# Transformer block with embedding convolution, multi-head attention and expert feed-forward

A Trainium2 kernel in raw Bass, and a series of changes to it. Each change is traced through the code, then its result is given.

The kernel embeds tokens through a one-hot matmul and a two-tap convolution, normalises them, runs eight attention steps (two batches of four head pairs), and ends with layer norms and expert feed-forward layers. PE works through a numbered list of items on three two-bank PSUM slots, while ACT takes exponentials and copies, DVE maxima and splits, Pool sums and scaling, and SP the transfers. Row maxima are taken ahead of the scores in 16 turns, one per step and query half, and reach the scores either through an extra matmul with max_rows_of or through a slot that ACT fills in advance from max_planes. The list FILLED names the units that use the filled slot. Counting semaphores such as filled, max_joined, rows_loaded, plane_loaded and filled_in order the engines and the SP transfers.

## The inputs

The reference program's inputs, by name, type and shape:

~~~text
x: int32 [2, 1024]
L0_tok_emb_table: float32 [125, 128]
L0_tok_conv_w: float32 [128, 4, 2]
L0_attn_Wq: float32 [512, 128]
L0_attn_Wk: float32 [512, 128]
L0_attn_Wv: float32 [512, 128]
L0_attn_Wo: float32 [128, 512]
L0_ffn_ln_g: float32 [128]
L0_ffn_ln_b: float32 [128]
L0_ffn_attn_w: float32 [128, 128]
L0_ffn_attn_b: float32 [128]
L0_ffn_gate_w: float32 [8, 128]
L0_ffn_fc1_w: float32 [8, 512, 128]
L0_ffn_fc1_b: float32 [8, 512]
L0_ffn_fc2_w: float32 [8, 128, 512]
L0_ffn_fc2_b: float32 [8, 128]
L0_ffn_next_w: float32 [128, 128]
L0_ffn_next_b: float32 [128]
~~~

## The kernel

This version passes the check below. Parts that the changes do not touch are left out, as marked.

~~~python
from contextlib import ExitStack
import concourse.bass as bass
from concourse import mybir
F32 = mybir.dt.float32
F32R = mybir.dt.float32r
I32 = mybir.dt.int32
ALU = mybir.AluOpType
ACT = mybir.ActivationFunctionType
AX = mybir.AxisListType
C = 128
B, S = 2, 1024
HEADS, D = 8, 64
PAIRS = HEADS // 2
STEPS = B * PAIRS
CHUNK = 128
NCH = B * S // CHUNK
KCH = S // CHUNK
GROUP = 4
NG = NCH // GROUP
E, HID = 8, 512
HC = HID // 128
DUOS = B * E // 2
TAPS = 2
EPS = 1e-5
SCALE = float(D) ** -0.5
BANK = 512
SLOTS = 3
UNITS = 2 * KCH
PARTS = KCH
TILES = KCH
CONV_BANK = (0, 1, 6, 7)
MAXES = [(v, qc, keys) for v in range(STEPS) for qc in range(KCH) for keys in range(2)]
AHEAD = 12
ROW_COUNT = 16 * 2 * GROUP
WARM_START = 7
IDS_BANK = (4, 5, 6, 7)
VOCAB_ROWS = 128
EARLY_EXPERTS, LATE_EXPERTS = range(4), range(4, E)
LATE_FEATURES = ("features",)
PROLOGUE = ([("k", 0), ("q", 0)] + [("max", *m) for m in MAXES[:6]] + [LATE_FEATURES]
            + [("max", *m) for m in MAXES[6:AHEAD]])
VALUES_BEHIND = {("q", 0): (0, 1), ("max", *MAXES[2]): (2, 3, 4, 5), ("max", *MAXES[5]): (6, 7),
                 ("max", *MAXES[7]): (8, 9, 10, 11), ("max", *MAXES[10]): (12, 13, 14, 15)}
EXP_TABLE_BEHIND = ("max", *MAXES[6])
FFN_ITEMS = {(STEPS - 1, 0): [("wo",)], (STEPS - 1, 3): [("nt",)], (STEPS - 1, 5): [("xa",)], (STEPS - 1, 6): [("last den", 0)]}
PREFILLED = (2, 4, 6)
UNFILLED = ((0, 2, 0), (STEPS - 1, 4, 0), (STEPS - 1, 4, 1))
def units_of(s, part):
    return [(s, 2 * (part % 4) + i, part // 4) for i in range(2)]
def beside_values(s, part):
    items = []
    if part == 0 and s + 1 < STEPS:
        items += [("k", s + 1), ("q", s + 1)]
    if part == 3 and s > 0:
        items.append(("den", s - 1))
    return items + FFN_ITEMS.get((s, part), [])
def part_items(s, part):
    maxes = [("max", *m) for m in MAXES[AHEAD + 2 * (s * PARTS + part):][:2]]
    items = maxes[:1]
    items += [("exp", *u) for u in units_of(s, part)] + maxes[1:]
    beside = beside_values(s, part)
    items += beside
    if part % 4 < 3:
        items.append(("fill", *units_of(s, part + 1)[0]))
    if s > 0 or part > 0:
        items += [("pv", *u) for u in units_of(*divmod(s * PARTS + part - 1, PARTS))]
    if part == 0 and s > 0:
        items.append(("o", s - 1, 1))
    if part == 4:
        items += [("o", s, 0)] * (s + 1 < STEPS) + [("inv", s - 1)] * (s > 0)
    if s == STEPS - 1 and part in (1, 2, 3):
        items.append(("norms", part))
    return items
def step_items(s):
    items = [item for part in range(PARTS) for item in part_items(s, part)]
    if s == STEPS - 1:
        items += [("join",)] + [("pv", *u) for u in units_of(s, PARTS - 1)] + [("hidden",), ("last den", 1)]
    return items
NO_SLOT = ("join", "hidden", "pv", "o", "inv", "norms", "fill")
def numbered(items, first):
    n = first
    for item in items:
        if item[0] in NO_SLOT:
            yield item, None
        else:
            yield item, n
            n += 1
STEP_ITEMS = [step_items(s) for s in range(STEPS)]
FIRST = [len(PROLOGUE)]
for items_of_step in STEP_ITEMS:
    FIRST.append(FIRST[-1] + len([i for i in items_of_step if i[0] not in NO_SLOT]))
ALL_ITEMS = PROLOGUE + [i for items_of_step in STEP_ITEMS for i in items_of_step if i[0] not in NO_SLOT]
FIRST_SLOT, LATE_SLOT, SUMS_SLOT = ((FIRST[-1] - 3 + i) % SLOTS for i in range(3))
def unit(s, kc, half):
    return s * UNITS + half * KCH + kc
WHOLE_SLOT = ("exp", "max", "k", "q")
FILLED = [item[1:] for n, item in enumerate(ALL_ITEMS)
          if item[0] == "exp" and item[2] in PREFILLED and item[1:] not in UNFILLED and ALL_ITEMS[n - SLOTS][0] in WHOLE_SLOT]
def filled_up_to(turn):
    return len([u for u in FILLED if 2 * u[0] + u[2] <= turn])
def tile_added(s, kc):
    return s // 2 * (KCH - 1) + (kc - 1 if kc > 1 else kc + 1)
def sums_made(s, half):
    return s // 2 * (KCH - 1) + (KCH - 3 if (s, half) == (STEPS - 1, 1) else KCH - 1)
def build(nc, x, tables, w_in, wo_in, small_in, next_b, fc_in, out):
    VOCAB = VOCAB_ROWS
    with ExitStack() as ctx:
        def sem(name):
            return ctx.enter_context(nc.semaphore(name))
        def sb(name, shape, dt=F32, scope=ctx):
            return scope.enter_context(nc.sbuf_tensor(name, shape, dt))
        slots = [ctx.enter_context(nc.psum_tensor(f"slot{i}", [128, 2 * BANK], F32)) for i in range(SLOTS)]
        acc_o = ctx.enter_context(nc.psum_tensor("acc_o", [128, 2 * BANK], F32))
        def bank(k):
            t = slots[k // 2] if k < 2 * SLOTS else acc_o
            return t[:, (k % 2) * BANK:(k % 2 + 1) * BANK]
# ... lines 117 to 139 left out
        with ExitStack() as att:
# ... lines 141 to 146 left out
            def operands(p, scope):
                return [sb(f"{name}{p}", [128, S], F32R, scope) for name in ("q_round", "q_rest", "k_round", "k_rest", "max_rows_of")]
            probs = [sb(f"probs{i}", [128, 2, BANK], F32, att) for i in range(TILES)]
            half_maxes = sb("half_maxes", [128, 2, KCH, 2], F32, att)
            maxes = sb("maxes", [128, 2, KCH], F32R, att)
            max_planes = [sb(f"max_plane{i}", [128, 2 * BANK], F32, att) for i in range(2)]
            minus_rows = sb("minus_rows", [128, CHUNK], F32R, att)
            odd_operands = operands(1, att)
            with ExitStack() as early:
                xR = sb("xR", [C, B * S], F32R, early)
                xL = sb("xL", [C, B * S], F32R, early)
                q_round, q_rest, k_round, k_rest, max_rows_of = zip(operands(0, early), odd_operands)
                wR = sb("wR", [C, 2, PAIRS, 2 * D], F32R, early)
                wL = sb("wL", [C, 2, PAIRS, 2 * D], F32R, early)
            fc_late = sb("fc_late", [128, E - len(EARLY_EXPERTS), 2, HC, C], F32, att)
            xaT = sb("xaT", [C, B * S], F32, att)
            h1n = sb("h1n", [128, KCH, C], F32, att)
            normed2 = sb("normed2", [128, KCH, C], F32, att)
            normT = sb("normT", [C, S], F32, att)
        wide = [t[:, :, :].rearrange("p h n -> p (h n)") for t in probs]
        hidT = [wide[i].rearrange("p (e r n) -> p e r n", e=2, r=HC) for i in range(2)]
        yT = [wide[2][:, i * 2 * CHUNK:(i + 1) * 2 * CHUNK] for i in range(2)]
        z_pre = [wide[2][:, (i + 2) * 2 * CHUNK:(i + 3) * 2 * CHUNK].rearrange("p (e c) -> p e c", e=2) for i in range(2)]
        z_act = [wide[3][:, i * 2 * CHUNK:(i + 1) * 2 * CHUNK].rearrange("p (e c) -> p e c", e=2) for i in range(2)]
        out_sb = [wide[3][:, (i + 2) * 2 * CHUNK:(i + 3) * 2 * CHUNK].rearrange("p (e c) -> p e c", e=2) for i in range(2)]
        flat = attn_out[:, :, :].rearrange("p s n -> p (s n)")
        h0 = flat[:, 0:NCH * C].rearrange("p (t c) -> p t c", c=C)
        x1 = flat[:, NCH * C:2 * NCH * C].rearrange("p (t c) -> p t c", c=C)
        PAD = 2 * NCH * C
        onehot = flat[:, PAD:PAD + B * (S + 1)].rearrange("p (b n) -> p b n", b=B)
        ids_rows = residual[0:NG, 0:GROUP, :].rearrange("p t c -> p (t c)")
        ids_whole, row_select = xL[0:NG, 0:BANK], xL[0:NG, BANK:BANK + NG]
        vflat = v_all[:, :, :, :].rearrange("p s k d -> p (s k d)")
        raw_w = vflat[:, 0:3 * PAIRS * C].rearrange("p (w r c) -> p w r c", w=3, c=C)
        embT, convT = tables_sb[:, 0:VOCAB], tables_sb[:, VOCAB:VOCAB + TAPS * C]
        fc_early = vflat[:, 0:len(EARLY_EXPERTS) * 2 * HC * C].rearrange("p (e w r c) -> p e w r c", w=2, r=HC, c=C)
        def expert(e):
            return fc_early[:, e] if e in EARLY_EXPERTS else fc_late[:, e - LATE_EXPERTS[0]]
        fc1_b_col = small[:, 2 * C:2 * C + E * HC]
        fc2_b_col = small[:, 2 * C + 32:2 * C + 40]
        g_col, b_col, attn_b_col = (small[:, 2 * C + 40 + i:2 * C + 41 + i] for i in range(3))
        attn_wT, next_wT = small[:, 0:C], small[:, C:2 * C]
        ids_loaded, tables_loaded, w_loaded = sem("ids_loaded"), sem("tables_loaded"), sem("w_loaded")
        small_loaded, wo_loaded, fc_loaded = sem("small_loaded"), sem("wo_loaded"), [sem("fc_loaded_early"), sem("fc_loaded_late")]
# ... lines 191 to 195 left out
        conv_filled, h0_made, residual_made = sem("conv_filled"), sem("h0_made"), sem("residual_made")
        xt_filled, x_rounded, x_rest = sem("xt_filled"), sem("x_rounded"), sem("x_rest")
        v_filled, v_sb = sem("v_filled"), sem("v_sb")
        x_stats, x_aggr, x_std, x_rstd, x_normed = (sem(n) for n in ("x_stats", "x_aggr", "x_std", "x_rstd", "x_normed"))
# ... lines 200 to 206 left out
        maxed = sem("maxed")
        max_joined = sem("max_joined")
        rows_loaded = sem("rows_loaded")
        rows_stored, plane_loaded, filled_in = sem("rows_stored"), sem("plane_loaded"), sem("filled_in")
        summed = [[sem(f"summed_{p}_{half}") for half in ("low", "high")] for p in ("even", "odd")]
# ... lines 212 to 230 left out
        def release(item):
# ... lines 232 to 240 left out
            if kind == "wo":
                return h1_made, 2
            if kind == "nt":
                return normT_made, 1
            if kind == "xa":
                return xa_made, 2
            return (inverted, STEPS + item[1]) if kind == "last den" else (den_copied, item[1] + 1)
        def head_rows(h):
            return slice(h * D, (h + 1) * D)
        last_pair = sums[STEPS % 2][0]
        duo_slots, late_slot = (slots[FIRST_SLOT], slots[SUMS_SLOT]), slots[LATE_SLOT]
        rows_dram = nc.dram_tensor("rows_scratch", [2, 2, BANK], F32, kind="Internal").ap()
        inv_dram = nc.dram_tensor("inv_scratch", [128, 2 * S // 128], F32, kind="Internal").ap()
        out_d = out.rearrange("b (j e p) c -> b j p e c", e=2, p=CHUNK)
        block = ctx.enter_context(nc.Block())
        @block.sync
        def _(sp):
            sp.dma_start(ids_rows.bitcast(I32), x.rearrange("b (g n) -> (b g) n", g=NG // B)).then_inc(ids_loaded, 16)
            sp.wait_ge(w_loaded, 48)
            sp.dma_start(small[:, :], small_in).then_inc(small_loaded, 16)
            sp.dma_start(next_b_row[:, :], next_b.rearrange("(a c) -> a c", a=1).partition_broadcast(128)
                         .rearrange("p a c -> p (a c)")).then_inc(small_loaded, 16)
            sp.dma_start(woT[:, :, :], wo_in).then_inc(wo_loaded, 16)
            def spread(s):
                sp.wait_ge(den_copied, s + 1)
                sp.dma_start(den_flat[:, :], den_sb[0:128:32, :]).then_inc(den_spread, 16)
                sp.wait_ge(inverted, s + 1)
                sp.dma_start(inv_dram[:, :], inv_flat[:, :]).then_inc(inv_stored, 16)
                sp.wait_ge(inv_stored, s * 16 + 16)
                if s > 0:
                    sp.wait_ge(normalised, s)
                for h in range(2):
                    sp.dma_start(inv_sb[h * D:(h + 1) * D, :],
                                 inv_dram[h * 64:(h + 1) * 64, :].rearrange("(a p) n -> a (p n)", a=1)
                                 .partition_broadcast(D).rearrange("p a n -> p (a n)")).then_inc(inv_loaded, 16)
            def max_rows(v, half):
                i = 2 * v + half
                if i > 0:
                    sp.wait_ge(max_joined, GROUP + i)
                if i > 0:
                    sp.wait_ge(rows_loaded, ROW_COUNT * i)
                for c in range(GROUP):
                    qc = half * GROUP + c
                    if i == 0:
                        sp.wait_ge(max_joined, c + 1)
                    for h in range(2):
                        sp.dma_start(max_rows_of[v % 2][h * D:h * D + 1, qc * CHUNK:(qc + 1) * CHUNK].bitcast(F32),
                                     maxes[:, h, qc:qc + 1].bitcast(F32)).then_inc(rows_loaded, 16)
                sp.wait_ge(rows_loaded, ROW_COUNT * (i + 1))
                if i > 1:
                    sp.wait_ge(plane_loaded, 16 * (i - 1))
                sp.dma_start(rows_dram[half], max_rows_of[v % 2][0:128:D, half * BANK:(half + 1) * BANK].bitcast(F32)).then_inc(rows_stored, 16)
                sp.wait_ge(rows_stored, 16 * i + 16)
                if i > 1:
                    sp.wait_ge(filled_in, filled_up_to(i - 2))
                sp.dma_start(max_planes[half][:, :], rows_dram[half:half + 1].rearrange("a h n -> a (h n)").partition_broadcast(128)
                             .rearrange("p a n -> p (a n)")).then_inc(plane_loaded, 16)
            def load_experts(which, loaded):
                for e in which:
                    sp.dma_start(expert(e), fc_in[e]).then_inc(loaded, 16)
            sp.wait_ge(pads_made, 1)
            max_rows(0, 0)
            early, late = list(EARLY_EXPERTS), list(LATE_EXPERTS)
            for s in range(STEPS):
                max_rows(s, 1)
                if s > 0:
                    spread(s - 1)
                if s + 1 < STEPS:
                    max_rows(s + 1, 0)
                if s == PAIRS:
                    sp.wait_ge(pv_done, unit(PAIRS, 0, 0))
                if s in (PAIRS, PAIRS + 1):
                    load_experts(early[s % PAIRS * 2:][:2], fc_loaded[0])
                elif s == STEPS - 2:
                    sp.wait_ge(split, 2 * STEPS)
                    load_experts(late[:2], fc_loaded[1])
            load_experts(late[2:], fc_loaded[1])
            for d in range(DUOS):
                if d < DUOS - 1:
                    sp.wait_ge(out_made, d + 1)
                else:
                    sp.wait_ge(last_out_made, 1)
                sp.dma_start(out_d[d // (DUOS // B), d % (DUOS // B)], out_sb[d % 2]).then_inc(out_stored[d % 2], 16)
# ... lines 324 to 326 left out
        def _(pe):
            def keep_warm(count, to):
                for _ in range(count):
                    pe.matmul(to[:, 0:128], ident[:, :], ident[:, :], start=True, stop=True)
            pe.wait_ge(consts_made, 1)
            keep_warm(WARM_START, bank(2))
            pe.wait_ge(ids_made, 1)
            for g in range(NG):
                pe.matmul(bank(IDS_BANK[g]), row_select[:, g:g + 1].broadcast_to([NG, 128]), ids_whole,
                          start=True, stop=True).then_inc(ids_spread, 1)
            pe.wait_ge(tables_loaded, 16)
            pe.matmul(bank(3)[:, 0:TAPS * C], embT, convT, start=True, stop=True).then_inc(folded_ready, 1)
            def conv(b):
                for g in range(b * NG // B, (b + 1) * NG // B):
                    pe.wait_ge(onehot_made, (g + 2) if b == 0 else NG + 1)
                    for j in range(GROUP):
                        c0 = (g * GROUP + j) * CHUNK - b * S
                        for t in range(TAPS):
                            last = pe.matmul(bank(CONV_BANK[g])[:, j * C:(j + 1) * C], onehot[:, b, c0 + t:c0 + t + CHUNK],
                                             folded[:, t * C:(t + 1) * C], start=(t == 0), stop=(t == TAPS - 1))
                    last.then_inc(conv_filled, 1)
            pe.wait_ge(folded_sb, 1)
            conv(0)
            conv(1)
            def x_to_features(g, to):
                for j in range(GROUP):
                    last = pe.transpose(to[:, j * CHUNK:(j + 1) * CHUNK], x1[:, g * GROUP + j, :], ident[:, :])
                return last
            def values(t):
                if t == 0:
                    pe.wait_ge(wv_rest, 1)
                    pe.wait_ge(h0_made, NG)
                elif t == KCH:
                    pe.wait_ge(x_rest, NG)
                if t >= 2:
                    pe.wait_ge(v_sb, t - 1)
                rows = slice(t * CHUNK, (t + 1) * CHUNK)
                for i, (xs, ws) in enumerate(((xR, wvR), (xL, wvR), (xR, wvL))):
                    last = pe.matmul(bank(6 + t % 2), xs[:, rows], ws[:, :], start=(i == 0), stop=(i == 2))
                last.then_inc(v_filled, 1)
            for g in range(NG // B):
                pe.wait_ge(x_normed, GROUP * (g + 1))
                x_to_features(g, bank(CONV_BANK[g])).then_inc(xt_filled, 1)
            def prep_item(item, slot):
                kind = item[0]
                if kind != "features":
                    v = item[1]
                    p = v % 2
                if kind in "qk":
                    w = "qk".index(kind)
                    for half in range(2):
                        if v == 0 and kind == "k":
                            pe.wait_ge(x_rest, half + 1)
                        cols = slice(v // PAIRS * S + half * BANK, v // PAIRS * S + (half + 1) * BANK)
                        for i, (ws, xs) in enumerate(((wR, xR), (wL, xR), (wR, xL))):
                            last = pe.matmul(slot[:, half * BANK:(half + 1) * BANK], ws[:, w, v % PAIRS, :], xs[:, cols],
                                             start=(i == 0), stop=(i == 2))
                elif kind == "features":
                    pe.wait_ge(x_late_normed, 1)
                    for g in range(NG // B, NG):
                        last = x_to_features(g, slot[:, g % (NG // B) * BANK:(g % (NG // B) + 1) * BANK])
                else:
                    _, _, qc, half = item
                    if qc == 0 and half == 0:
                        pe.wait_ge(rounded, 2 * v + 2)
                    for h in range(2):
                        last = pe.matmul(slot[:, h * BANK:(h + 1) * BANK],
                                         q_round[p][head_rows(h), qc * CHUNK:(qc + 1) * CHUNK],
                                         k_round[p][head_rows(h), half * BANK:(half + 1) * BANK], start=True, stop=True)
                last.then_inc(filled, 1)
            def wo_half(b, half, slot):
                for j in range(half * GROUP, (half + 1) * GROUP):
                    for r in range(PAIRS):
                        last = pe.matmul(slot[:, j * C:(j + 1) * C], attn_out[:, b * PAIRS + r, j * CHUNK:(j + 1) * CHUNK],
                                         woT[:, r, :], start=(r == 0), stop=(r == PAIRS - 1))
                return last
            def norm_transposed(b, slot):
                pe.wait_ge(n2_made, KCH * (b + 1))
                for j in range(KCH):
                    last = pe.transpose(slot[:, j * CHUNK:(j + 1) * CHUNK], normed2[:, j, :], ident[:, :])
                return last
            def xa_half(b, half, slot):
                cols = slice(half * BANK, (half + 1) * BANK)
                if half == 0:
                    pe.wait_ge(normT_made, b + 1)
                    pe.wait_ge(n1_made, KCH * (b + 1))
                pe.matmul(slot[:, cols], attn_wT, normT[:, cols], start=True, stop=False, skip_group_check=True)
                for j in range(half * GROUP, (half + 1) * GROUP):
                    last = pe.matmul(slot[:, j * CHUNK:(j + 1) * CHUNK], h1n[:, j, :], ident[:, :],
                                     start=False, stop=True, skip_group_check=True)
                return last
            def ffn_item(item, slot):
                kind = item[0]
                if kind == "wo":
# ... lines 421 to 423 left out
                    last = wo_half(0, 1, slot)
                elif kind == "nt":
                    last = norm_transposed(0, slot)
                else:
                    pe.wait_ge(small_loaded, 32)
                    xa_half(0, 0, slot)
                    last = xa_half(0, 1, slot)
                last.then_inc(filled, 1)
            def scores(item, slot):
                _, s, kc, half = item
                p, keys, cols = s % 2, slice(kc * CHUNK, (kc + 1) * CHUNK), slice(half * BANK, (half + 1) * BANK)
                if kc == 0 and half == 0:
                    pe.wait_ge(split, 2 * s + 2)
                terms = [(k_round[p], q_round[p]), (k_round[p], q_rest[p]), (k_rest[p], q_round[p])]
                ahead = item[1:] in FILLED
                if not ahead:
                    terms.append((minus_rows, max_rows_of[p]))
                for i, (ks, qs) in enumerate(terms):
                    if i == 3 and kc == 0:
                        pe.wait_ge(rows_loaded, ROW_COUNT * (2 * s + half + 1))
                    for h in range(2):
                        stationary = ks[head_rows(h), :] if i == 3 else ks[head_rows(h), keys]
                        last = pe.matmul(slot[:, h * BANK:(h + 1) * BANK], stationary, qs[head_rows(h), cols],
                                         start=(i == 0 and not ahead), stop=(i == len(terms) - 1), skip_group_check=ahead)
                last.then_inc(filled, 1)
            def weigh_values(item):
                _, s, kc, half = item
                cols = slice(half * BANK, (half + 1) * BANK)
                pe.wait_ge(exped, unit(s, kc, half) + 1)
                if kc == 0 and s > 0:
                    pe.wait_ge(o_copied, 2 * s - 1 + half)
                for h in range(2):
                    last = pe.matmul(acc_o[head_rows(h), cols], v_all[:, s, kc, head_rows(h)],
                                     probs[unit(s, kc, half) % TILES][:, h, :], start=(kc == 0), stop=(kc == KCH - 1))
                last.then_inc(pv_done, 1)
            def denominators(s, slot):
                for half in range(2):
                    pe.wait_ge(summed[s % 2][half], sums_made(s, half))
                for half in range(2):
                    for h in range(2):
                        quad = 32 * (2 * h + half)
                        last = pe.matmul(slot[quad:quad + 32, 0:BANK], ones[:, 0:32], sums[s % 2][half][:, h, :], start=True, stop=True)
                last.then_inc(filled, 1)
            def last_denominators(half, slot):
                s = STEPS - 1
                parts = [sums[s % 2][half]]
                pe.wait_ge(summed[s % 2][half], sums_made(s, half))
                if half == 1:
                    pe.wait_ge(joined, 1)
                    parts.append(last_pair)
                for h in range(2):
                    for i, part in enumerate(parts):
                        last = pe.matmul(slot[head_rows(h), 0:BANK], ones[:, :], part[:, h, :],
                                         start=(i == 0), stop=(i == len(parts) - 1))
                last.then_inc(filled, 1)
# ... lines 479 to 497 left out
            def second(d):
                pe.wait_ge(hid_made, 2 * HC * (d + 1))
                if d >= 2:
                    pe.wait_ge(z_biased, d - 1)
                for i in range(2):
                    e = d % (DUOS // B) * 2 + i
                    o = (d % 2) * BANK + i * CHUNK
                    for r in range(HC):
                        last = pe.matmul(acc_o[:, o:o + CHUNK], expert(e)[:, 1, r, :], hidT[d % 2][:, i, r, :],
                                         start=(r == 0), stop=(r == HC - 1))
                last.then_inc(y_filled, 1)
            def third(d):
                pe.wait_ge(y_made, d + 1)
                for i in range(2):
                    o = (d % 2) * BANK + 2 * CHUNK + i * C
                    last = pe.matmul(acc_o[:, o:o + C], yT[d % 2][:, i * CHUNK:(i + 1) * CHUNK], next_wT,
                                     start=True, stop=True)
                last.then_inc(z_filled, 1)
# ... lines 516 to 547 left out
            def late_wo(half):
                pe.wait_ge(last_normalised, half + 1)
                wo_half(1, half, late_slot).then_inc(wo_filled, 1)
# ... lines 551 to 573 left out
        def _(act):
# ... lines 575 to 579 left out
            def relu(g):
                act.wait_ge(conv_filled, g + 1)
                act.activation(h0[:, g * GROUP:(g + 1) * GROUP, :],
                               bank(CONV_BANK[g]).rearrange("p (t c) -> p t c", c=C), ACT.Relu).then_inc(h0_made, 1)
            def x_round(g, source):
                act.copy(xR[:, g * BANK:(g + 1) * BANK], source).then_inc(x_rounded, 1)
            def x_sqrt(g):
                own = slice(g * GROUP % KCH, g * GROUP % KCH + GROUP)
                act.wait_ge(x_aggr, GROUP * (g + 1))
                act.activation(std[:, 0, own], mv[:, own, 1], ACT.Sqrt, bias=eps[:, 0:1]).then_inc(x_std, 1)
            act.wait_ge(w_loaded, 48)
# ... lines 591 to 602 left out
            def act_item(item, n):
# ... lines 604 to 618 left out
                elif kind in "qk":
                    act.wait_ge(filled, n + 1)
                    act.copy((q_round if kind == "q" else k_round)[item[1] % 2][:, :], slot[:, :]).then_inc(rounded, 1)
                elif kind == "den":
                    act.wait_ge(filled, n + 1)
# ... lines 624 to 633 left out
            def ln_sqrt(b):
                act.wait_ge(ln_aggr, KCH * (b + 1))
                act.activation(std[:, 0, :], mv[:, :, 1], ACT.Sqrt, bias=eps[:, 0:1]).then_inc(ln_std, 1)
                act.activation(std[:, 1, :], mv[:, :, 1], ACT.Sqrt, scale=1.0 + EPS,
                               bias=eps_squared[:, 0:1]).then_inc(ln_std, 1)
            def early_norms(which, dst, done):
                for j in range(KCH):
                    act.activation(dst[:, j, :], residual[:, j, :], ACT.Identity, bias=shift[:, which, j:j + 1],
                                   scale=rstd[:, which, j:j + 1]).then_inc(done, 1)
            def norm_t(b, slot):
                if b == 0:
                    act.wait_ge(small_loaded, 32)
                act.activation(normT[:, :], slot[:, :], ACT.Identity, bias=b_col, scale=g_col).then_inc(normT_made, 1)
            def xa_copy(b, half, slot):
                act.activation(xaT[:, b * S + half * BANK:b * S + (half + 1) * BANK], slot[:, half * BANK:(half + 1) * BANK],
                               ACT.Identity, bias=attn_b_col).then_inc(xa_made, 1)
            def value_copy(t):
                b, kc = divmod(t, KCH)
                act.wait_ge(v_filled, t + 1)
                act.copy(v_all[:, b * PAIRS:(b + 1) * PAIRS, kc, :],
                         bank(6 + t % 2).rearrange("p (r d) -> p r d", r=PAIRS)).then_inc(v_sb, 1)
            def fill(unit_item):
                _, s, kc, half = unit_item
                n = ALL_ITEMS.index(("exp", s, kc, half))
                act.wait_ge(*release(ALL_ITEMS[n - SLOTS]))
                act.wait_ge(plane_loaded, 16 * (2 * s + half) + 16)
                act.activation(slots[n % SLOTS][:, :], max_planes[half][:, :], ACT.Copy, scale=-1.0).then_inc(filled_in, 1)
            def o_copy(s, half):
                cols = slice(half * BANK, (half + 1) * BANK)
                if s == 0 and half == 0:
                    act.wait_ge(residual_made, NG)
                act.wait_ge(pv_done, unit(s, KCH - 1, half) + 1)
                act.copy(attn_out[:, s, cols], acc_o[:, cols]).then_inc(o_copied, 1)
# ... lines 667 to 690 left out
            def gelu_hidden(d):
                act.wait_ge(hid_filled, d + 1)
                if d >= 2:
                    act.wait_ge(y_filled, d - 1)
                slot = duo_slots[d % 2][:, :].rearrange("p (e r n) -> p e r n", e=2, r=HC)
                for i in range(2):
                    e = d % (DUOS // B) * 2 + i
                    for r in range(HC):
                        act.activation(hidT[d % 2][:, i, r, :], slot[:, i, r], ACT.Gelu,
                                       bias=fc1_b_col[:, e * HC + r:e * HC + r + 1]).then_inc(hid_made, 1)
            def gelu_z(d):
                act.wait_ge(z_biased, d + 1)
                if d >= 2:
                    act.wait_ge(out_made, d - 1)
                act.activation(z_act[d % 2], z_pre[d % 2], ACT.Gelu).then_inc(z_made, 1)
            def late_norm_t():
                act.wait_ge(nt_filled, 1)
                norm_t(1, late_slot)
            def late_xa():
                for half in range(2):
                    act.wait_ge(xa_filled, half + 1)
                    xa_copy(1, half, late_slot)
# ... lines 713 to 728 left out
        def _(dve):
# ... lines 730 to 736 left out
            def make_onehot(g):
                b, first = g // (NG // B), g % (NG // B) * BANK
                dve.wait_ge(ids_spread, g + 1)
                dve.tensor_scalar(onehot[:, b, 1 + first:1 + first + BANK], bank(IDS_BANK[g]), iota_f[:, 0:1], None,
                                  ALU.is_equal).then_inc(onehot_made, 1)
# ... lines 742 to 747 left out
            def x_statistics(g):
                if g == NG // B:
                    dve.wait_ge(x_normed, KCH)
                dve.wait_ge(h0_made, g + 1)
                chunks = range(g * GROUP, (g + 1) * GROUP)
                for t in chunks:
                    dve.bn_stats(stats[:, t % KCH, :], h0[:, t, :]).then_inc(x_stats, 1)
                for t in chunks:
                    dve.wait_ge(x_stats, t + 1)
                    dve.bn_aggr(mv[:, t % KCH, :], stats[:, t % KCH, :]).then_inc(x_aggr, 1)
            def x_inverse(g):
                own = slice(g * GROUP % KCH, g * GROUP % KCH + GROUP)
                dve.wait_ge(x_std, g + 1)
                dve.reciprocal(rstd[:, 0, own], std[:, 0, own]).then_inc(x_rstd, 1)
            def x_normalise(g):
                dve.wait_ge(x_rstd, g + 1)
                for t in range(g * GROUP, (g + 1) * GROUP):
                    dve.tensor_scalar(x1[:, t, :], h0[:, t, :], mv[:, t, 0:1], rstd[:, 0, t:t + 1],
                                      ALU.subtract, ALU.mult).then_inc(x_normed, 1)
            def x_rests(g, source):
                dve.wait_ge(x_rounded, g + 1)
                dve.tensor_tensor(xL[:, g * BANK:(g + 1) * BANK], source,
                                  xR[:, g * BANK:(g + 1) * BANK].bitcast(F32), ALU.subtract).then_inc(x_rest, 1)
            def weight_rests(w):
                dve.wait_ge(weights_sb, 2 - w)
                dve.tensor_tensor(wL[:, w, :, :], raw_w[:, w],
                                  wR[:, w, :, :].bitcast(F32), ALU.subtract).then_inc(w_rest, 1)
            def dve_item(item, n):
                kind, slot = item[0], slots[n % SLOTS]
                if kind == "features":
                    for g in range(NG // B, NG):
                        x_rests(g, slot[:, g % (NG // B) * BANK:(g % (NG // B) + 1) * BANK])
                elif kind in "qk":
                    v = item[1]
                    whole, rest = (q_round, q_rest) if kind == "q" else (k_round, k_rest)
                    dve.wait_ge(rounded, 2 * v + (1 if kind == "k" else 2))
                    dve.tensor_tensor(rest[v % 2][:, :], slot[:, :], whole[v % 2][:, :].bitcast(F32),
                                      ALU.subtract).then_inc(split, 1)
                elif kind == "max":
                    _, v, qc, keys = item
                    dve.wait_ge(filled, n + 1)
                    dve.reduce_max(half_maxes[:, :, qc, keys], slot[:, :].rearrange("p (h n) -> p h n", h=2),
                                   AX.X).then_inc(maxed, 1)
                    own, turn = slice(qc - GROUP + 1, qc + 1), 2 * v + qc // GROUP
                    if turn == 0:
                        own = slice(qc, qc + 1)
                    if keys == 1 and (turn == 0 or qc % GROUP == GROUP - 1):
                        dve.wait_ge(maxed, MAXES.index(item[1:]) + 1)
                        if turn > 1:
                            dve.wait_ge(rows_loaded, ROW_COUNT * (turn - 1))
                        dve.reduce_max(maxes[:, :, own], half_maxes[:, :, own, :], AX.X).then_inc(max_joined, 1)
                elif kind == "wo":
                    dve.wait_ge(filled, n + 1)
                    for half in range(2):
                        add_and_stats(0, half, slot)
                elif kind == "last den":
                    half = item[1]
                    cols = slice(half * BANK, (half + 1) * BANK)
                    dve.wait_ge(filled, n + 1)
                    dve.reciprocal(attn_out[:, STEPS - 1, cols], slot[:, 0:BANK]).then_inc(inverted, 1)
                    dve.wait_ge(inverted, STEPS + half)
                    dve.wait_ge(pv_done, unit(STEPS - 1, KCH - 1, half) + 1)
                    dve.tensor_tensor(attn_out[:, STEPS - 1, cols], acc_o[:, cols], attn_out[:, STEPS - 1, cols],
                                      ALU.mult).then_inc(last_normalised, 1)
            def join_last_pair():
                dve.wait_ge(den_copied, STEPS - 1)
                dve.wait_ge(exped, unit(STEPS - 1, KCH - 1, 1) + 1)
                dve.tensor_tensor(last_pair[:, :, :], probs[KCH - 2][:, :, :], probs[KCH - 1][:, :, :], ALU.add).then_inc(joined, 1)
            def invert(s):
                dve.wait_ge(den_spread, s * 16 + 16)
                dve.reciprocal(inv_flat[:, :], den_flat[:, :]).then_inc(inverted, 1)
            def add_and_stats(b, half, slot):
                own = range(half * GROUP, (half + 1) * GROUP)
                chunks = slice(b * KCH + half * GROUP, b * KCH + (half + 1) * GROUP)
                if b == 0 and half == 0:
                    dve.wait_ge(residual_made, NG)
                if b == 1 and half == 0:
                    dve.wait_ge(n1_made, KCH)
                dve.tensor_tensor(residual[:, chunks, :], slot[:, half * BANK:(half + 1) * BANK]
# ... lines 827 to 833 left out
            def ln_inverse(b):
                dve.wait_ge(ln_std, 2 * (b + 1))
                dve.reciprocal(rstd[:, :, :], std[:, :, :]).then_inc(ln_rstd, 1)
                dve.wait_ge(ln_rstd, b + 1)
            def ln_shift():
                for which in range(2):
                    dve.scalar_tensor_tensor(shift[:, which, :], mv[:, :, 0], -1.0, rstd[:, which, :],
                                             ALU.mult, ALU.mult).then_inc(shifted, 1)
            def late_norms(which, dst, done):
                for j in range(KCH):
                    dve.tensor_scalar(dst[:, j, :], residual[:, KCH + j, :], mv[:, j, 0:1], rstd[:, which, j:j + 1],
                                      ALU.subtract, ALU.mult).then_inc(done, 1)
            def dve_step(s):
                for item, n in numbered(STEP_ITEMS[s], FIRST[s]):
                    if item[0] == "inv":
                        invert(item[1])
                    elif item[0] == "join":
                        join_last_pair()
                    elif item == ("norms", 1):
                        ln_inverse(0)
                        ln_shift()
                    elif n is not None:
                        dve_item(item, n)
# ... lines 857 to 876 left out
            def y_bias(d):
                e = d % (DUOS // B) * 2
                if d == 0:
                    dve.wait_ge(small_loaded, 32)
                dve.wait_ge(y_filled, d + 1)
                dve.tensor_tensor(yT[d % 2].rearrange("c (e n) -> c e n", e=2),
                                  acc_o[:, (d % 2) * BANK:(d % 2) * BANK + 2 * CHUNK].rearrange("c (e n) -> c e n", e=2),
                                  fc2_b_col[:, e:e + 2].unsqueeze(2).broadcast_to([C, 2, CHUNK]), ALU.add).then_inc(y_made, 1)
            def z_bias(d):
                dve.wait_ge(z_filled, d + 1)
                if d >= 2:
                    dve.wait_ge(z_made, d - 1)
                dve.tensor_tensor(z_pre[d % 2],
                                  acc_o[:, (d % 2) * BANK + 2 * CHUNK:(d % 2 + 1) * BANK].rearrange("p (e c) -> p e c", e=2),
                                  next_b_row[:, :].unsqueeze(1).broadcast_to([128, 2, C]), ALU.add).then_inc(z_biased, 1)
            def late_add_and_stats(half):
                dve.wait_ge(wo_filled, half + 1)
                add_and_stats(1, half, late_slot)
# ... lines 895 to 916 left out
        def _(pool):
# ... lines 918 to 947 left out
            def add(s, kc, half):
# ... lines 949 to 959 left out
                first = probs[kc - 2] if kc < 4 else chain
                pool.tensor_tensor(chain[:, :, :], first[:, :, :], probs[kc][:, :, :], ALU.add).then_inc(own, 1)
            def join_chains(s, half):
                even, own = sums[s % 2][half], summed[s % 2][half]
                pool.wait_ge(own, sums_made(s, half) - 1)
                pool.tensor_tensor(even[:, :, :], even[:, :, :], odd_sum[:, :, :], ALU.add).then_inc(own, 1)
            def normalise(s):
                pool.wait_ge(inv_loaded, s * 32 + 32)
                pool.tensor_tensor(attn_out[:, s, :], attn_out[:, s, :], inv_sb[:, :], ALU.mult).then_inc(normalised, 1)
# ... lines 969 to 982 left out
_OUT = ((2, 1024, 128), "float32")
# ... lines 984 to 1005 left out
def kernel(**inputs):
# ... lines 1007 to 1011 left out
    for name, a in laid_out(inputs).items():
        arrays[f"in_{name}"] = a
        args.append(nc.dram_tensor(f"in_{name}", a.shape, mybir.dt.from_np(a.dtype), kind="ExternalInput").ap())
    args.append(nc.dram_tensor("out_h", _OUT[0], mybir.dt.from_np(np.dtype(_OUT[1])), kind="ExternalOutput").ap())
# ... lines 1016 to 1019 left out
~~~

## The check

Each version is built for the chip and then run in the instruction-level simulator with its race detector on. The run must end, and the outputs must be finite and agree with the reference within bounds. A version can fail by a data race (a PSUM bank conflict among them), a semaphore race, a deadlock, NaN or inf, wrong values, a read of memory that it has not written, or a refusal by the build. The simulator fills memory that was never written with NaN and refuses most reads of bytes that still belong to an earlier tile.

## Change 1, to the kernel above

~~~diff
--- before.py
+++ after.py
@@ -31,7 +31,8 @@
 CONV_BANK = (0, 1, 6, 7)
 MAXES = [(v, qc, keys) for v in range(STEPS) for qc in range(KCH) for keys in range(2)]
 AHEAD = 12
-ROW_COUNT = 16 * 2 * GROUP
+def rows_out(turn):
+    return 16 * (GROUP + 2 * turn)
 WARM_START = 7
 IDS_BANK = (4, 5, 6, 7)
 VOCAB_ROWS = 128
@@ -43,8 +44,8 @@
                  ("max", *MAXES[7]): (8, 9, 10, 11), ("max", *MAXES[10]): (12, 13, 14, 15)}
 EXP_TABLE_BEHIND = ("max", *MAXES[6])
 FFN_ITEMS = {(STEPS - 1, 0): [("wo",)], (STEPS - 1, 3): [("nt",)], (STEPS - 1, 5): [("xa",)], (STEPS - 1, 6): [("last den", 0)]}
-PREFILLED = (2, 4, 6)
-UNFILLED = ((0, 2, 0), (STEPS - 1, 4, 0), (STEPS - 1, 4, 1))
+PREFILLED = (0, 2, 4, 6)
+UNFILLED = ((0, 0, 0), (0, 2, 0), (STEPS - 1, 4, 0), (STEPS - 1, 4, 1))
 def units_of(s, part):
     return [(s, 2 * (part % 4) + i, part // 4) for i in range(2)]
 def beside_values(s, part):
@@ -60,8 +61,8 @@
     items += [("exp", *u) for u in units_of(s, part)] + maxes[1:]
     beside = beside_values(s, part)
     items += beside
-    if part % 4 < 3:
-        items.append(("fill", *units_of(s, part + 1)[0]))
+    if (s, part) != (STEPS - 1, PARTS - 1):
+        items.append(("fill", *units_of(*divmod(s * PARTS + part + 1, PARTS))[0]))
     if s > 0 or part > 0:
         items += [("pv", *u) for u in units_of(*divmod(s * PARTS + part - 1, PARTS))]
     if part == 0 and s > 0:
@@ -275,22 +276,21 @@
                                  .partition_broadcast(D).rearrange("p a n -> p (a n)")).then_inc(inv_loaded, 16)
             def max_rows(v, half):
                 i = 2 * v + half
-                if i > 0:
+                if i > 1:
+                    sp.wait_ge(rows_loaded, 16 * (i - 1))
+                    sp.wait_ge(plane_loaded, 16 * (i - 1))
+                if i == 0:
+                    for c in range(GROUP):
+                        sp.wait_ge(max_joined, c + 1)
+                        sp.dma_start(rows_dram[half, :, c * CHUNK:(c + 1) * CHUNK].rearrange("h p -> p h"),
+                                     maxes[:, :, c].bitcast(F32), allow_slow_non_contiguous=True).then_inc(rows_stored, 16)
+                else:
                     sp.wait_ge(max_joined, GROUP + i)
-                if i > 0:
-                    sp.wait_ge(rows_loaded, ROW_COUNT * i)
-                for c in range(GROUP):
-                    qc = half * GROUP + c
-                    if i == 0:
-                        sp.wait_ge(max_joined, c + 1)
                     for h in range(2):
-                        sp.dma_start(max_rows_of[v % 2][h * D:h * D + 1, qc * CHUNK:(qc + 1) * CHUNK].bitcast(F32),
-                                     maxes[:, h, qc:qc + 1].bitcast(F32)).then_inc(rows_loaded, 16)
-                sp.wait_ge(rows_loaded, ROW_COUNT * (i + 1))
-                if i > 1:
-                    sp.wait_ge(plane_loaded, 16 * (i - 1))
-                sp.dma_start(rows_dram[half], max_rows_of[v % 2][0:128:D, half * BANK:(half + 1) * BANK].bitcast(F32)).then_inc(rows_stored, 16)
-                sp.wait_ge(rows_stored, 16 * i + 16)
+                        sp.dma_start(rows_dram[half, h].rearrange("(c p) -> p c", p=CHUNK),
+                                     maxes[:, h, half * GROUP:(half + 1) * GROUP].bitcast(F32), allow_slow_non_contiguous=True).then_inc(rows_stored, 16)
+                sp.wait_ge(rows_stored, rows_out(i))
+                sp.dma_start(max_rows_of[v % 2][0:128:D, half * BANK:(half + 1) * BANK].bitcast(F32), rows_dram[half]).then_inc(rows_loaded, 16)
                 if i > 1:
                     sp.wait_ge(filled_in, filled_up_to(i - 2))
                 sp.dma_start(max_planes[half][:, :], rows_dram[half:half + 1].rearrange("a h n -> a (h n)").partition_broadcast(128)
@@ -439,8 +439,8 @@
                 if not ahead:
                     terms.append((minus_rows, max_rows_of[p]))
                 for i, (ks, qs) in enumerate(terms):
-                    if i == 3 and kc == 0:
-                        pe.wait_ge(rows_loaded, ROW_COUNT * (2 * s + half + 1))
+                    if i == 3 and kc < 2:
+                        pe.wait_ge(rows_loaded, 16 * (2 * s + half + 1))
                     for h in range(2):
                         stationary = ks[head_rows(h), :] if i == 3 else ks[head_rows(h), keys]
                         last = pe.matmul(slot[:, h * BANK:(h + 1) * BANK], stationary, qs[head_rows(h), cols],
@@ -794,7 +794,7 @@
                     if keys == 1 and (turn == 0 or qc % GROUP == GROUP - 1):
                         dve.wait_ge(maxed, MAXES.index(item[1:]) + 1)
                         if turn > 1:
-                            dve.wait_ge(rows_loaded, ROW_COUNT * (turn - 1))
+                            dve.wait_ge(rows_stored, rows_out(turn - 2))
                         dve.reduce_max(maxes[:, :, own], half_maxes[:, :, own, :], AX.X).then_inc(max_joined, 1)
                 elif kind == "wo":
                     dve.wait_ge(filled, n + 1)
~~~

The change writes the row maxima from maxes to rows_dram first, loads max_rows_of from there, recounts rows_loaded and rows_stored, and adds key chunk 0 to the prefilled units. Two things are to be checked: whether each rows_loaded threshold is reached only after the loads into max_rows_of that it stands for have landed, and whether rows_dram and maxes are rewritten only after their earlier readers finish.

Each turn i makes one load into max_rows_of worth 16, so turn i stands for 16 * (i + 1), the threshold in `scores`. Key chunk 1 is never in PREFILLED, so unit (s, 1, half) always reaches that wait, in part 4i counted over all steps. The join behind turn i + 1 takes maximum 8i + 15, which `part_items` puts in part 4i + 1, and DVE's `dve.wait_ge(filled, n + 1)` counts the earlier unit's increment. Load i has thus landed before load i + 1 is issued, so PE's thresholds and SP's 16 * (i - 1) each have one meaning.

Turn i rewrites rows_dram[half], last read in turn i - 2; SP first waits for i - 1 row loads and i - 1 plane transfers. Planes and stores span 128 partitions, 16 engines each. By the Trainium skill's DMA page an engine's increment lands after its earlier writes, so the stores awaited at rows_out(i - 1) prove the plane of turn i - 2. For maxes, four stores and then two per turn give `16 * (GROUP + 2 * turn)`; DVE waits for `rows_out(turn - 2)` before rewriting those columns.

Verdict: it passes the check.

Result: the version passed the check.

## Change 2, to the kernel above

~~~diff
--- before.py
+++ after.py
@@ -356,8 +356,8 @@
                 if t == 0:
                     pe.wait_ge(wv_rest, 1)
                     pe.wait_ge(h0_made, NG)
-                elif t == KCH:
-                    pe.wait_ge(x_rest, NG)
+                elif t >= KCH and t % GROUP == 0:
+                    pe.wait_ge(x_rest, t // GROUP + 1)
                 if t >= 2:
                     pe.wait_ge(v_sb, t - 1)
                 rows = slice(t * CHUNK, (t + 1) * CHUNK)
~~~

The change replaces the single wait for x_rest to reach NG at t == KCH in values by a wait at each group of the second batch. Two things are to be checked: whether x_rest at t // GROUP + 1 covers every column of xR and xL that the group's matmuls read, and whether the later k and q projections of the second batch still run behind the full x_rest count.

DVE's `x_rests(g)` waits for `x_rounded` at g + 1, writes columns g * 512 to g * 512 + 511 of xL, and adds one to x_rest. The groups run in order on DVE's FIFO queue, so x_rest at g + 1 covers groups 0 to g of both xR and xL. In `values`, t = 8 now waits for 3 and t = 12 for 4. The matmuls for t = 8 to 11 read columns 1024 to 1535, exactly group 2; those for t = 12 to 15 read columns 1536 to 2047, group 3. Each wait covers what its four chunks read.

The projections for v of 4 and above read columns from 1024 on, and `prep_item` waits for x_rest only when `v == 0 and kind == "k"`. `VALUES_BEHIND` attaches (12, 13, 14, 15) to `("max", *MAXES[10])`, which is in PROLOGUE, while ("k", 4) comes in part 0 of step 3. PE has therefore passed the wait for 4, equal to NG, before any projection of the second batch.

Verdict: it passes the check.

Result: the version passed the check.

## Change 3, on top of change 1

~~~diff
--- before.py
+++ after.py
@@ -44,8 +44,8 @@
                  ("max", *MAXES[7]): (8, 9, 10, 11), ("max", *MAXES[10]): (12, 13, 14, 15)}
 EXP_TABLE_BEHIND = ("max", *MAXES[6])
 FFN_ITEMS = {(STEPS - 1, 0): [("wo",)], (STEPS - 1, 3): [("nt",)], (STEPS - 1, 5): [("xa",)], (STEPS - 1, 6): [("last den", 0)]}
-PREFILLED = (0, 2, 4, 6)
-UNFILLED = ((0, 0, 0), (0, 2, 0), (STEPS - 1, 4, 0), (STEPS - 1, 4, 1))
+PREFILLED = (2, 4, 6)
+UNFILLED = ((0, 2, 0), (STEPS - 1, 4, 0), (STEPS - 1, 4, 1))
 def units_of(s, part):
     return [(s, 2 * (part % 4) + i, part // 4) for i in range(2)]
 def beside_values(s, part):
@@ -276,8 +276,9 @@
                                  .partition_broadcast(D).rearrange("p a n -> p (a n)")).then_inc(inv_loaded, 16)
             def max_rows(v, half):
                 i = 2 * v + half
+                if i > 0:
+                    sp.wait_ge(rows_loaded, 16 * i)
                 if i > 1:
-                    sp.wait_ge(rows_loaded, 16 * (i - 1))
                     sp.wait_ge(plane_loaded, 16 * (i - 1))
                 if i == 0:
                     for c in range(GROUP):
~~~

The change takes key chunk 0 out of PREFILLED, leaves its fill items listed, and makes max_rows wait for the previous turn's rows_loaded increment. Two things are to be checked: whether ACT's fills, filled_in and scores all follow the same FILLED list, and whether rows_loaded at 16 * (2 * s + half + 1) proves that the rows of max_rows_of read by scores have landed.

`FILLED` is built from ALL_ITEMS, which holds no fill item, and `filled_up_to` and `ahead = item[1:] in FILLED` both read it. Listing a fill does not make it one: the kernel above already lists (0, 2, 0), (7, 4, 0) and (7, 4, 1), which UNFILLED excludes, and (7, 2, 1), which has `nt` three slots before it. Were those filled, filled_in would run ahead of `filled_up_to`, and ACT would write slots that `scores` opens with start=True. The chunk 0 entries left in the list now belong to the same class, so counts, fills and scores agree.

With chunk 0 outside FILLED, every unit (s, 0, half) has four terms and reaches the wait for 16 * (2 * s + half + 1), which is 16 * (i + 1) for turn i. Turn i + 1 begins with `sp.wait_ge(rows_loaded, 16 * i)` for its own i, so its load is issued only after the i + 1 earlier ones have landed. The threshold can be met by load i alone, and the later chunks of the half follow on PE. Unit (7, 0, 1) takes the final 256.

Verdict: it passes the check.

Result: the version passed the check.

## Change 4, on top of change 1

~~~diff
--- before.py
+++ after.py
@@ -276,8 +276,9 @@
                                  .partition_broadcast(D).rearrange("p a n -> p (a n)")).then_inc(inv_loaded, 16)
             def max_rows(v, half):
                 i = 2 * v + half
+                if i > 0:
+                    sp.wait_ge(rows_loaded, 16 * i)
                 if i > 1:
-                    sp.wait_ge(rows_loaded, 16 * (i - 1))
                     sp.wait_ge(plane_loaded, 16 * (i - 1))
                 if i == 0:
                     for c in range(GROUP):
~~~

The change makes max_rows wait, from the second turn on, until rows_loaded counts every earlier load into max_rows_of, where it previously allowed for one fewer. Two things are to be checked: whether the increments that rows_loaded at 16 * i needs all come from transfers already issued, and whether the later arrival of max_planes leaves the fill, filled_in and max_joined waits free of a cycle.

Every call of `max_rows` issues one load into max_rows_of worth 16. When turn i begins, SP has issued the loads of turns 0 to i - 1, which is i loads and 16 * i in all. The wait `sp.wait_ge(rows_loaded, 16 * i)` asks for exactly these, and they need no further step of any engine to finish. Load i is issued behind that wait, so PE's threshold 16 * (2 * s + half + 1) has a single meaning too.

The plane of turn i is first needed by the fill of its chunk 0, listed in part 4i - 1 counted over all steps. On the way there SP waits for max_joined at GROUP + i, from maximum 8i + 7 in part 4i - 3, and for `filled_up_to(i - 2)`, whose last fill is listed in part 4i - 6. Of SP's transfers, the join's own waits ask only for `rows_out(turn - 2)`, stores made two turns earlier. All of these stand earlier in the item order than the fill that needs the plane, and the added wait depends on transfers alone, so no cycle closes.

Verdict: it passes the check.

Result: the version passed the check.

## Change 5, on top of change 1

~~~diff
--- before.py
+++ after.py
@@ -439,7 +439,7 @@
                 if not ahead:
                     terms.append((minus_rows, max_rows_of[p]))
                 for i, (ks, qs) in enumerate(terms):
-                    if i == 3 and kc < 2:
+                    if i == 3 and kc == 0:
                         pe.wait_ge(rows_loaded, 16 * (2 * s + half + 1))
                     for h in range(2):
                         stationary = ks[head_rows(h), :] if i == 3 else ks[head_rows(h), keys]
~~~

The change limits the wait on rows_loaded in scores to units of key chunk 0, where it previously covered chunks 0 and 1. Two things are to be checked: whether each matmul of minus_rows with max_rows_of at kc == 1 is ordered after the load of that turn's rows, and whether the units of key chunk 0 that are not in FILLED reach the remaining wait.

`FILLED` holds every chunk 0 unit except (0, 0, 0), since the item three places before each is an exp or a max. Those units have three terms, so i never reaches 3, and chunk 1 units now skip the wait. Unit (0, 1, 1) reads half 1 of max_rows_of[0] with no rows_loaded wait ordering it behind turn 1's load.

Unit (0, 0, 0) does reach the wait, with threshold 16. It lies in part 0, before maximum (0, 7, 1) in part 1, so it separates the loads of turns 0 and 1.

The chunk 1 wait in part 4 used to separate turn 1's load from turn 2's. SP's own wait in turn 2 asks only for 16 * (2 - 1) = 16, so no rows_loaded wait stands between them. In turn 3, `sp.wait_ge(rows_loaded, 16 * (i - 1))` asks for 32 with three loads issued: turn 1's brings the count to 32, turn 2's to 48, and either can meet it. That is a semaphore race over rows_dram[1]. What a wait proves must be fixed before accesses can be ordered by it, so this is met before turn 3's rewrite of rows_dram[1] is judged.

Verdict: it fails with a semaphore race.

Result: the version failed with a semaphore race.

~~~text
SemaphoreRace: SP (I-86) waits for semaphore $143 rows_loaded >= 32, which can be met by SP (I-73) (incremented it to 32) and also by SP (I-81) (incremented it to 48): on hardware the wait may pass after either.
~~~

## Change 6, on top of change 4

~~~diff
--- before.py
+++ after.py
@@ -440,7 +440,7 @@
                 if not ahead:
                     terms.append((minus_rows, max_rows_of[p]))
                 for i, (ks, qs) in enumerate(terms):
-                    if i == 3 and kc < 2:
+                    if i == 3 and kc == 0:
                         pe.wait_ge(rows_loaded, 16 * (2 * s + half + 1))
                     for h in range(2):
                         stationary = ks[head_rows(h), :] if i == 3 else ks[head_rows(h), keys]
~~~

The change limits the wait on rows_loaded in scores to key chunk 0, with max_rows waiting for each earlier load before a new turn. Two things are to be checked: whether the first unit outside FILLED in each half reads max_rows_of only after that turn's load has landed, and whether the plane_loaded wait in fill orders that same load before the matmuls on PE.

Chunk 0 units other than (0, 0, 0) are all in `FILLED`: three items before each stands an exp or a max, for (7, 0, 1) the exp of (7, 7, 0). They have three terms and never reach i == 3. The first unit outside FILLED in those halves is chunk 1, whose matmul of minus_rows with max_rows_of no longer waits for rows_loaded.

`fill` waits for plane_loaded at 16 * (2 * s + half) + 16, which counts transfers into max_planes. The rows are a separate transfer, issued earlier on the same queue and on a two-row pattern. The plane's count is of that other transfer, and no rows_loaded wait is left between the rows' load and these matmuls.

The counts break at the end. SP's waits reach 16 * 15 = 240 in turn 15, whose load then raises rows_loaded to 256. Only s = 7, half = 1 gives 256 in `scores`, and (7, 0, 1) skips it, so the program ends with that increment unawaited, a semaphore race. Whatever orders the chunk 1 reads, the missing waiter follows from the counts alone.

Verdict: it fails with a semaphore race.

Result: the version failed with a semaphore race.

~~~text
SemaphoreRace: The program ends on core 0 but no engine of the core is ordered after these semaphore increments. Wait for each on core 0 before the program ends (a plain Pool drain also waits for Pool's own DMAs):
  semaphore $143 rows_loaded: SP (I-254) (incremented it to 256)
~~~

## Change 7, to the kernel above

~~~diff
--- before.py
+++ after.py
@@ -43,8 +43,8 @@
                  ("max", *MAXES[7]): (8, 9, 10, 11), ("max", *MAXES[10]): (12, 13, 14, 15)}
 EXP_TABLE_BEHIND = ("max", *MAXES[6])
 FFN_ITEMS = {(STEPS - 1, 0): [("wo",)], (STEPS - 1, 3): [("nt",)], (STEPS - 1, 5): [("xa",)], (STEPS - 1, 6): [("last den", 0)]}
-PREFILLED = (2, 4, 6)
-UNFILLED = ((0, 2, 0), (STEPS - 1, 4, 0), (STEPS - 1, 4, 1))
+PREFILLED = (0, 2, 4, 6)
+UNFILLED = ((0, 0, 0), (0, 2, 0), (STEPS - 1, 4, 0), (STEPS - 1, 4, 1))
 def units_of(s, part):
     return [(s, 2 * (part % 4) + i, part // 4) for i in range(2)]
 def beside_values(s, part):
~~~

The change adds key chunk 0 to PREFILLED and exempts the unit (0, 0, 0), leaving part_items and the waits in scores as they were. Two things are to be checked: whether part_items lists a fill for every unit in FILLED, so that filled_in can reach filled_up_to, and whether units of key chunk 1 read max_rows_of only after rows_loaded has covered it.

`part_items` lists a fill only under `if part % 4 < 3`, for the first unit of the next part. Parts 3 and 7 list none, and these are the parts before chunk 0 units. With 0 in PREFILLED, `FILLED` begins (0, 4, 0), (0, 6, 0), (0, 0, 1). The first two are filled from parts 1 and 2, which brings filled_in to 2; the third has no fill item.

Unit (0, 0, 1) is item 34. Its matmuls have start=(i == 0 and not ahead), False, so they accumulate onto the fill and need filled_in at 3. PE stops there with filled at 34. ACT's exp of that unit needs filled at 35. The next fill, (0, 2, 1), is listed in part 4 behind that exp, so filled_in stays at 2. PE waits for ACT and ACT waits for PE: a deadlock, with DVE held at filled 37 for the max of item 36.

Of chunk 1, unit (0, 1, 0) follows the wait of (0, 0, 0) for 128 rows_loaded; (0, 1, 1) is item 35, behind the stop. SP's later wait for `filled_up_to(1)` = 6 is likewise beyond reach, but PE halts first.

Verdict: it deadlocks.

Result: the version deadlocked.

~~~text
DeadlockException: Deadlock detected!
simulate(): machine quiescent with 44 timeline(s) still parked — deadlock:
  core 0 I-2936: parked on SemWait { wait: SyncWait { sync_type: semaphore, id: 136, ant_name: Some("filled"), wait_mode: sem_ge_imm, wait_value: Some(35), wait_reg: None }, receive_overhead_ns: 4 }
  core 0 I-3914: parked on SemWait { wait: SyncWait { sync_type: semaphore, id: 136, ant_name: Some("filled"), wait_mode: sem_ge_imm, wait_value: Some(37), wait_reg: None }, receive_overhead_ns: 7 }
  core 0 I-3916: parked on DeviceAcquire { device: Engine { engine: DVE, component: WAIT_STAGE }, role: OTHER, parts: DeviceParts { mask: 65535, mode: 0 } }
  core 0 I-3918: parked on DeviceAcquire { device: Engine { engine: DVE, component: WAIT_STAGE }, role: OTHER, parts: DeviceParts { mask: 65535, mode: 0 } }
[cut]
~~~
